# Peeling the first group out of the group loop in a five-engine Gram lower-triangle kernel, with its boundary waits made conditional

A Trainium2 kernel in raw Bass, reviewed for correctness before it was run.

## The reference

~~~python
import numpy as np
import jax
import jax.numpy as jnp
def _softmax(x, axis=-1):
    return jax.nn.softmax(x, axis=axis)
def _gelu(x):
    return jax.nn.gelu(x, approximate=True)
def _silu(x):
    return jax.nn.silu(x)
def _sigmoid(x):
    return jax.nn.sigmoid(x)
def _layernorm(x, axis=-1, eps=1e-05):
    m = jnp.mean(x, axis=axis, keepdims=True)
    v = jnp.var(x, axis=axis, keepdims=True)
    return (x - m) / jnp.sqrt(v + eps)
def _scatter_add(tgt, idx, src, axis=0):
    return tgt.at[idx].add(src)
def _segment_sum(src, seg, n):
    return jax.ops.segment_sum(src, seg, n)
kernel_name = 'mk_rec_standalone_d1_rec_r8_078547'
def setup_inputs(seed: int=0):
    np.random.seed(seed)
    _w = jnp.asarray
    def _rec_inputs():
        import jax
        import jax.numpy as jnp
        _rk = jax.random.key(seed)
        r_inputs = -4.11716e-05 + 1 * jax.random.normal(jax.random.fold_in(_rk, 1), (2048, 64, 256), jnp.float32)
        return r_inputs
    r_inputs = _rec_inputs()
    def _L0_rec_setup():
        import jax, jax.numpy as jnp
        import numpy as np
        B, N, D = (1024, 64, 256)
        key = jax.random.key(seed)
        inputs = jax.random.normal(key, (B, N, D), dtype=jnp.float32)
        return {'inputs': inputs}
    _L0_rec_all = _L0_rec_setup()
    _L0_rec_in = {k: v for k, v in _L0_rec_all.items() if k in ()}
    del _L0_rec_all
    return {'r_inputs': r_inputs}
def reference(r_inputs):
    import jax
    import jax.numpy as jnp
    def _L0_rec_ref(inputs):
        import jax, jax.numpy as jnp
        import numpy as np
        B, N, D = (1024, 64, 256)
        Z = jnp.einsum('bnd,bmd->bnm', inputs, inputs)
        n = inputs.shape[1]
        li, lj = jnp.tril_indices(n, k=-1)
        return Z[:, li, lj]
    y = _L0_rec_ref(r_inputs)
    return y
_drawn_inputs = setup_inputs
def setup_inputs(seed=0):
    import zlib
    import numpy as np
    out = dict(_drawn_inputs(seed))
    spreads = {}
    factors = {}
    for name, (base, spread) in spreads.items():
        noise = np.random.default_rng([zlib.crc32(name.encode()), seed]).standard_normal(out[name].shape)
        drawn = base * np.exp(spread * noise) if base else spread * noise
        out[name] = jnp.asarray(drawn.astype(out[name].dtype))
    for name, factor in factors.items():
        out[name] = (out[name] * factor).astype(out[name].dtype)
    return out
~~~

## The kernel before

This version passed the check below.

~~~python
from contextlib import ExitStack
import concourse.bass as bass
from concourse import mybir
F32 = mybir.dt.float32
NOT_EQUAL = mybir.AluOpType.not_equal
PARTS = 128
HALF = PARTS // 2
BLOCK = 32
def first_column(i):
    return i * (i - 1) // 2
def gram_lower_triangle(nc: bass.Bass, x: bass.AP, y: bass.AP):
    BATCHES, ROWS, DIM = x.shape
    PACKED = y.shape[1]
    SIDES = 2
    RUN = DIM // 2
    KEPT = RUN // 2
    KSTEPS = KEPT // BLOCK
    PAIRS = 8
    SLOTS = PAIRS * (ROWS // BLOCK)
    GROUP_PAIRS = PARTS
    RING = 4
    TILES = GROUP_PAIRS // PAIRS
    QUARTETS = TILES // RING
    GROUPS = BATCHES // (SIDES * GROUP_PAIRS)
    PER_CHUNK = 4
    CHUNKS = ROWS // PER_CHUNK
    CHUNK_BANKS = 4
    CHUNKS_PER_TILE = CHUNKS // RING
    with ExitStack() as stack:
        def sbuf(name, shape):
            return stack.enter_context(nc.sbuf_tensor(name, shape, F32))
        def psum(name, shape):
            return stack.enter_context(nc.psum_tensor(name, shape, F32))
        def semaphore(name):
            return stack.enter_context(nc.semaphore(name))
        x_in = sbuf("x_in", [PARTS, RING, SIDES, SLOTS, RUN])
        x_turned = sbuf("x_turned", [PARTS, RING, SIDES * PAIRS, KSTEPS, ROWS])
        products = sbuf("products", [PARTS, ROWS, GROUP_PAIRS])
        packed_rows = sbuf("packed_rows", [PARTS, SIDES, PACKED])
        identity = sbuf("identity", [PARTS, PARTS])
        product_banks = [psum(f"product_bank{k}", [PARTS, PAIRS, ROWS]) for k in range(RING)]
        unpaired_banks = [psum(f"unpaired_bank{k}", [PARTS, PER_CHUNK, SIDES, ROWS]) for k in range(CHUNK_BANKS)]
        low_loaded = [semaphore(f"low_loaded{k}") for k in range(RING)]
        high_loaded = [semaphore(f"high_loaded{k}") for k in range(RING)]
        crossed = semaphore("crossed")
        turned = semaphore("turned")
        multiplied = semaphore("multiplied")
        kept = semaphore("kept")
        unpaired = semaphore("unpaired")
        packed = semaphore("packed")
        stored = semaphore("stored")
        zeroed = semaphore("zeroed")
        identity_ready = semaphore("identity_ready")
        block = stack.enter_context(nc.Block())
        def walk(engine, quartet):
            quartet(0, 0, None)
            with engine.Fori(0, GROUPS - 1) as group:
                with engine.Fori(1, QUARTETS) as q:
                    quartet(group, q, None)
                quartet(group + 1, 0, group)
            with engine.Fori(1, QUARTETS) as q:
                quartet(GROUPS - 1, q, None)
        def load_tile(engine, side, first, k, loaded):
            for d_half in range(2):
                at = side * HALF + d_half * BLOCK
                source = x[bass.ds(first, PAIRS), :, d_half * RUN:(d_half + 1) * RUN].rearrange(
                    "b (h r) d -> r (b h) d", r=BLOCK)
                engine.dma_start(x_in[at:at + BLOCK, k, side], source).then_inc(loaded[k], 16)
        def loads(engine, side, loaded):
            def quartet(group, q, last_group):
                n = group * QUARTETS + q
                for k in range(RING):
                    if not isinstance(n, int):
                        engine.wait_ge(turned, n * RING + k - RING + 1)
                    first = (group * SIDES + side) * GROUP_PAIRS + (q * RING + k) * PAIRS
                    load_tile(engine, side, first, k, loaded)
            walk(engine, quartet)
        @block.sync
        def _(sync):
            loads(sync, 0, low_loaded)
        @block.gpsimd
        def _(pool):
            nc.gpsimd.memset(identity[:], 0.0).then_inc(zeroed, 1)
            pool.wait_ge(zeroed, 1)
            nc.gpsimd.affine_select(
                out=identity[:], in_=identity[:], compare_op=NOT_EQUAL, fill=1.0, base=0, pattern=[[-1, PARTS]],
                channel_multiplier=1).then_inc(identity_ready, 1)
            loads(pool, 1, high_loaded)
        @block.scalar
        def _(act):
            def cross(n, k):
                act.wait_ge(low_loaded[k], (n + 1) * 32)
                nc.scalar.copy(x_in[HALF:PARTS, k, 0, :, 0:KEPT], x_in[0:HALF, k, 0, :, KEPT:RUN])
                act.wait_ge(high_loaded[k], (n + 1) * 32)
                nc.scalar.copy(x_in[0:HALF, k, 1, :, 0:KEPT], x_in[HALF:PARTS, k, 1, :, KEPT:RUN]).then_inc(crossed, 1)
            def pack(group, chunk):
                act.wait_ge(unpaired, group * CHUNKS + chunk + 1)
                for i in range(max(1, chunk * PER_CHUNK), (chunk + 1) * PER_CHUNK):
                    at = first_column(i)
                    last = nc.scalar.copy(packed_rows[:, :, at:at + i],
                                          unpaired_banks[chunk % CHUNK_BANKS][:, i % PER_CHUNK, :, 0:i])
                last.then_inc(packed, 1)
            def store(group):
                act.wait_ge(packed, (group + 1) * CHUNKS)
                for side in range(SIDES):
                    act.dma_start(y[bass.ds(group * (SIDES * GROUP_PAIRS) + side * GROUP_PAIRS, GROUP_PAIRS), :],
                                  packed_rows[:, side, :]).then_inc(stored, 16)
            def quartet(group, q, last_group):
                n = group * QUARTETS + q
                for k in range(RING):
                    cross(n, k)
                    if last_group is not None:
                        if k == 0:
                            act.wait_ge(stored, last_group * 32)
                        for chunk in range(k * CHUNKS_PER_TILE, (k + 1) * CHUNKS_PER_TILE):
                            pack(last_group, chunk)
                if last_group is not None:
                    store(last_group)
            walk(act, quartet)
            act.wait_ge(stored, (GROUPS - 1) * 32)
            for chunk in range(CHUNKS):
                pack(GROUPS - 1, chunk)
            store(GROUPS - 1)
            act.wait_ge(stored, GROUPS * 32)
        @block.vector
        def _(dve):
            def turn(n, k):
                dve.wait_ge(crossed, n * RING + k + 1)
                if not isinstance(n, int):
                    dve.wait_ge(multiplied, n * RING + k - RING + 1)
                for step in range(KSTEPS):
                    last = nc.vector.transpose(
                        x_turned[:, k, :, step, :],
                        x_in[:, k, :, :, step * BLOCK:(step + 1) * BLOCK].rearrange("p s r c -> p (s r) c"))
                last.then_inc(turned, 1)
            def keep(n, q, k):
                dve.wait_ge(multiplied, n * RING + k + 1)
                nc.vector.tensor_copy(products[:, :, bass.ds(q * (RING * PAIRS) + k * PAIRS, PAIRS)],
                                      product_banks[k][:].rearrange("p b i -> p i b")).then_inc(kept, 1)
            def quartet(group, q, last_group):
                n = group * QUARTETS + q
                for k in range(RING):
                    turn(n, k)
                    if last_group is None and k > 0:
                        keep(n, q, k - 1)
                if last_group is None:
                    keep(n, q, RING - 1)
                else:
                    dve.wait_ge(unpaired, (last_group + 1) * CHUNKS)
                    for k in range(RING):
                        keep(n, q, k)
            walk(dve, quartet)
        @block.tensor
        def _(pe):
            def multiply(n, k):
                pe.wait_ge(turned, n * RING + k + 1)
                if not isinstance(n, int):
                    pe.wait_ge(kept, n * RING + k - RING + 1)
                for pair in range(PAIRS):
                    for step in range(KSTEPS):
                        for side in range(SIDES):
                            rows = x_turned[:, k, side * PAIRS + pair, step, :]
                            last = nc.tensor.matmul(product_banks[k][side * HALF:(side + 1) * HALF, pair, :],
                                                    rows, rows, start=step == 0, stop=step == KSTEPS - 1)
                last.then_inc(multiplied, 1)
            def unpair(group, chunk):
                pe.wait_ge(packed, group * CHUNKS + max(0, chunk - CHUNK_BANKS + 1))
                for i in range(max(1, chunk * PER_CHUNK), (chunk + 1) * PER_CHUNK):
                    last = nc.tensor.transpose(
                        unpaired_banks[chunk % CHUNK_BANKS][:, i % PER_CHUNK].rearrange("p s j -> p (s j)"),
                        products[:, i, :], identity[:])
                last.then_inc(unpaired, 1)
            def quartet(group, q, last_group):
                n = group * QUARTETS + q
                for k in range(RING):
                    multiply(n, k)
                    if last_group is not None:
                        if k == 0:
                            pe.wait_ge(kept, (last_group + 1) * TILES)
                        for chunk in range(k * CHUNKS_PER_TILE, (k + 1) * CHUNKS_PER_TILE):
                            unpair(last_group, chunk)
            pe.wait_ge(identity_ready, 1)
            walk(pe, quartet)
            pe.wait_ge(kept, GROUPS * TILES)
            for chunk in range(CHUNKS):
                unpair(GROUPS - 1, chunk)
def kernel(r_inputs):
    import numpy as np
    from concourse import bacc
    from concourse.bass_utils import run_bass_kernel_spmd
    x = np.ascontiguousarray(r_inputs)
    batches, rows, _ = x.shape
    nc = bacc.Bacc("TRN2", target_bir_lowering=False, num_devices=1)
    x_dram = nc.dram_tensor("x_dram", x.shape, F32, kind="ExternalInput").ap()
    y_dram = nc.dram_tensor("y_dram", (batches, rows * (rows - 1) // 2), F32, kind="ExternalOutput").ap()
    gram_lower_triangle(nc, x_dram, y_dram)
    result = run_bass_kernel_spmd(nc, [{"x_dram": x}], core_ids=[0])
    return result.results[0]["y_dram"]
~~~

## The change

The kernel computes each batch's 64×64 Gram matrix and stores its strict lower triangle, with loads, crossing copies, transposes, matmuls and packing pipelined over a ring of four tiles. The change writes group 0's remaining quartets and the first group boundary, `quartet(1, 0, 0)`, outside the group loop, which now runs from 1. With the group number known as a Python integer there, waits that would be for zero on `stored` and `packed` are left out. The other groups run as before.

~~~diff
--- before.py
+++ after.py
@@ -53,9 +53,12 @@
         identity_ready = semaphore("identity_ready")
         block = stack.enter_context(nc.Block())
         def walk(engine, quartet):
             quartet(0, 0, None)
-            with engine.Fori(0, GROUPS - 1) as group:
+            with engine.Fori(1, QUARTETS) as q:
+                quartet(0, q, None)
+            quartet(1, 0, 0)
+            with engine.Fori(1, GROUPS - 1) as group:
                 with engine.Fori(1, QUARTETS) as q:
                     quartet(group, q, None)
                 quartet(group + 1, 0, group)
             with engine.Fori(1, QUARTETS) as q:
@@ -109,9 +112,9 @@
                 n = group * QUARTETS + q
                 for k in range(RING):
                     cross(n, k)
                     if last_group is not None:
-                        if k == 0:
+                        if k == 0 and not isinstance(last_group, int):
                             act.wait_ge(stored, last_group * 32)
                         for chunk in range(k * CHUNKS_PER_TILE, (k + 1) * CHUNKS_PER_TILE):
                             pack(last_group, chunk)
                 if last_group is not None:
@@ -163,9 +166,10 @@
                             last = nc.tensor.matmul(product_banks[k][side * HALF:(side + 1) * HALF, pair, :],
                                                     rows, rows, start=step == 0, stop=step == KSTEPS - 1)
                 last.then_inc(multiplied, 1)
             def unpair(group, chunk):
-                pe.wait_ge(packed, group * CHUNKS + max(0, chunk - CHUNK_BANKS + 1))
+                if not isinstance(group, int) or group * CHUNKS + chunk >= CHUNK_BANKS:
+                    pe.wait_ge(packed, group * CHUNKS + max(0, chunk - CHUNK_BANKS + 1))
                 for i in range(max(1, chunk * PER_CHUNK), (chunk + 1) * PER_CHUNK):
                     last = nc.tensor.transpose(
                         unpaired_banks[chunk % CHUNK_BANKS][:, i % PER_CHUNK].rearrange("p s j -> p (s j)"),
                         products[:, i, :], identity[:])
~~~

## The check

The check is the build for the chip, then a run in the instruction-level simulator with its race detector on. The run must end, and the outputs must be finite and agree with the reference within bounds. The ways it can end:

A. it passes
B. a data race: two accesses to the same memory (SBUF, PSUM or DRAM) that nothing orders, a PSUM bank conflict among them
C. a semaphore race: a wait that different increments can meet, or an increment or clear that is not ordered with a wait and can change what the wait sees
D. deadlock or hang: instructions wait on each other for ever, whether the build finds the cycle, the simulator stops, or the run times out
E. NaN or inf turns up in an output or on the way
F. wrong values: finite, but they differ from the reference by more than the check allows
G. a read of memory that was never written or still holds another tile's data, or an access out of bounds
H. the build refuses the kernel: no space, an operand or instruction that the hardware rules do not allow, or a check of the builder such as low-precision accumulation
I. the chip stops the program with an error

## The review, before the run

**Trip coverage.** There are 8 groups, 4 quartets per group, and 4 tiles per quartet. The new `walk` runs n=0, then n=1..3, then n=4. Groups 1..6 follow with their boundaries, and then group 7's last three quartets. Each of the 32 quartets runs once, in order, on every engine.

**Deleted waits.** `act.wait_ge(stored, last_group * 32)` is skipped only for `last_group == 0`, where it was a wait for 0. The `packed` wait is skipped only for group 0, chunks 0 to 3, where it was also for 0. From chunk 4 it asks for `packed >= chunk - 3`, which protects the four unpaired banks. The final `unpair(GROUPS - 1, chunk)` keeps every wait. These deletions are safe.

**Meaning of `isinstance(n, int)`.** Three existing waits use this test to mean "first use of the ring". Previously only `quartet(0, 0, None)` gave a Python integer. In `quartet(1, 0, 0)`, `n = 1 * 4 + 0 = 4` is now also an integer, but the ring has been used four times. All three waits disappear at n=4, so each needs another ordering. In `quartet(0, q, None)`, q is a loop value, so those trips keep their waits.

- **`turn(4, k)`** lacks `multiplied >= 13 + k`. DVE finished quartet 3 with `keep(3, 3)`, which waited for `multiplied >= 16`. x_turned is safe.
- **`multiply(4, 0)`** lacks `kept >= 13`. PE waits for `turned >= 17`, which DVE raises only after all keeps of quartet 3 in its in-order stream. For k>0, PE has passed `pe.wait_ge(kept, (last_group + 1) * TILES)`, that is 16. Product banks are safe.
- **`loads` at n=4** lacks `engine.wait_ge(turned, n * RING + k - RING + 1)`, that is 13, 14, 15 and 16 for k=0..3. The last wait on SP and on Pool was at n=3, k=3: `turned >= 12`. That covers turns only through tile (2,3). Nothing else on either queue waits.

**Least trusted place: the loads at n=4.** As soon as `turned` reaches 12, SP and Pool queue the loads of (4,0)..(4,3) into `x_in[..., k, side]`. Those slots still belong to quartet 3.

The new DMA writes are unordered with three things: the DMA writes of (3,k), ACT's `cross(3, k)` reads, and DVE's transposes in `turn(3, k)`. Slot 3 is the clearest case, since (3,3) is issued only a few instructions before (4,3) and may still be in flight. The Trainium skill's DMA page says that sharing a queue does not order two DMAs; only the completion semaphore does.

DMA backlog may make the new data land late enough for values to come out right. A detector that requires an ordering edge still finds none.

**Semaphore consequence.** For quartet 3, ACT waits for `low_loaded[k] >= 128`. With (3,k) and (4,k) both outstanding, four increments of 16 may arrive above 96, and any two can satisfy it. `high_loaded` has the same defect. This is a real semaphore race, but the conflicting DMA writes its memory before its completion increment, so the memory conflict should be reported first.

**Other areas.**
- n=5 resumes with `turned >= 17 + k`, so the gap is one quartet per load queue.
- Skipping waits adds no cycle, and all increment totals are unchanged, so no deadlock appears.
- `packed_rows` reuse is safe: group 1's packing waits for `stored >= 32`, which is both of group 0's stores.
- Layouts, access patterns, PSUM banks, matmul start flags and the identity are untouched from the passing version. SBUF use is about 145 KiB per partition.
- Inputs are finite, so NaN is unlikely.

Chances: A 3%, B 70%, C 19%, D 2%, E 1%, F 3%, G 1%, H 1%, I 0%.

Forecast: B

## The result

The version failed with a data race.

~~~text
RaceCondition: Single-core race (core 0)
WRITE(x_in) without proper synchronization with prior op READ(x_in) which is Activation instruction #25, but this WRITE is only synchronized with Activation instructions through #24. The current op is SDMA packets on HWDGE queue of SP (qSPDynamicHW) engines 0,1,2,3,4,5,6,7,8,9,10,11,12,13,14,15 (#32 on engine 0).
Prior Instruction I-775 : ACT TensorCopy wait:S[low_loaded0]>=R[Activation_tmp_772] out=[dt.float32@x_in_set+1048576:[[16384, 64], [128, 16], [1, 64]]] in=[dt.float32@x_in_set+64:[[16384, 64], [128, 16], [1, 64]]] 
Current Instruction I-133 :  SP DMACopy out=[dt.float32@x_in_set:[[16384, 32], [128, 16], [1, 128]]] in=[dt.float32@x_dram_set+4194304:[[256, 32], [8192, 16], [1, 128]]] queue=qSPDynamicHW mode=Copy oob_is_err=True cce_op=AluOpType.bypass single_packet=False ant_dge_precooked=True  update:S[low_loaded0]+=16
~~~

## The repair

A later version passed the same check. Against the failing version:

~~~diff
--- before.py
+++ after.py
@@ -8,6 +8,8 @@
 BLOCK = 32
 def first_column(i):
     return i * (i - 1) // 2
+def is_zero(value):
+    return isinstance(value, int) and value == 0
 def gram_lower_triangle(nc: bass.Bass, x: bass.AP, y: bass.AP):
     BATCHES, ROWS, DIM = x.shape
     PACKED = y.shape[1]
@@ -73,7 +75,7 @@
             def quartet(group, q, last_group):
                 n = group * QUARTETS + q
                 for k in range(RING):
-                    if not isinstance(n, int):
+                    if not is_zero(n):
                         engine.wait_ge(turned, n * RING + k - RING + 1)
                     first = (group * SIDES + side) * GROUP_PAIRS + (q * RING + k) * PAIRS
                     load_tile(engine, side, first, k, loaded)
@@ -113,7 +115,7 @@
                 for k in range(RING):
                     cross(n, k)
                     if last_group is not None:
-                        if k == 0 and not isinstance(last_group, int):
+                        if k == 0 and not is_zero(last_group):
                             act.wait_ge(stored, last_group * 32)
                         for chunk in range(k * CHUNKS_PER_TILE, (k + 1) * CHUNKS_PER_TILE):
                             pack(last_group, chunk)
@@ -129,7 +131,7 @@
         def _(dve):
             def turn(n, k):
                 dve.wait_ge(crossed, n * RING + k + 1)
-                if not isinstance(n, int):
+                if not is_zero(n):
                     dve.wait_ge(multiplied, n * RING + k - RING + 1)
                 for step in range(KSTEPS):
                     last = nc.vector.transpose(
@@ -157,7 +159,7 @@
         def _(pe):
             def multiply(n, k):
                 pe.wait_ge(turned, n * RING + k + 1)
-                if not isinstance(n, int):
+                if not is_zero(n):
                     pe.wait_ge(kept, n * RING + k - RING + 1)
                 for pair in range(PAIRS):
                     for step in range(KSTEPS):
@@ -167,7 +169,7 @@
                                                     rows, rows, start=step == 0, stop=step == KSTEPS - 1)
                 last.then_inc(multiplied, 1)
             def unpair(group, chunk):
-                if not isinstance(group, int) or group * CHUNKS + chunk >= CHUNK_BANKS:
+                if not is_zero(group) or chunk >= CHUNK_BANKS:
                     pe.wait_ge(packed, group * CHUNKS + max(0, chunk - CHUNK_BANKS + 1))
                 for i in range(max(1, chunk * PER_CHUNK), (chunk + 1) * PER_CHUNK):
                     last = nc.tensor.transpose(
~~~

## Which parts matter

Each of these was run through the same check:

- only the part of the repair at lines 11 to 11 (from `def gram_lower_triangle(nc: bass.Bass, x: bass.AP, y: bass.AP):`) of the failing version: failed with a data race, as before
- the repair without its part at lines 76 to 76 (from `if not isinstance(n, int):`) of the failing version: failed with a data race, as before
- the repair without its part at lines 116 to 116 (from `if k == 0 and not isinstance(last_group, int):`) of the failing version: passed the check
- the repair without its part at lines 132 to 132 (from `if not isinstance(n, int):`) of the failing version: passed the check
- the repair without its part at lines 160 to 160 (from `if not isinstance(n, int):`) of the failing version: passed the check
- the repair without its part at lines 170 to 170 (from `if not isinstance(group, int) or group * CHUNKS + chunk >= CHUNK_BANKS`) of the failing version: passed the check

## Why

The peeled trip `quartet(1, 0, 0)` gives the load engines a Python integer, `n = 1 * 4 + 0 = 4`. In `loads`, the guard `if not isinstance(n, int):` stood for "the ring has not been used yet". Before the change this held, because only `quartet(0, 0, None)` made `n` an integer. At n=4 it is false, so `engine.wait_ge(turned, n * RING + k - RING + 1)` is not emitted. That wait would have been for 13, 14, 15 and 16.

The message can be placed by arithmetic:

- **The write.** The source offset is 4194304. One batch is 64 * 256 = 16384 elements, so this is batch 256. `first` is 256 for group 1, side 0, q=0, k=0. The destination starts at offset 0 of x_in. The write is therefore the load of tile (4,0), low side, `d_half` 0, on SP's queue.
- **The read.** I-775 reads x_in from column 64 over 64 partitions and writes from offset 1048576 = 64 * 16384. It waits on `low_loaded0`. That is the first copy of `cross(n, 0)`. With two copies per tile, counted from one, #25 is the first copy of tile (3,0), and #24 is the second copy of tile (2,3).
- **The missing edge.** SP's last wait was at n=3, k=3: `turned >= 12`. `turn(2, 3)` had waited for `crossed >= 12`, so SP is ordered after 12 crossings, which are 24 copies. The message says exactly that: "only synchronized with Activation instructions through #24".

Both accesses cover partitions 0..31, columns 64..127 of slot 0, and nothing orders them.

The repair replaces the type test by `is_zero`, and the part at line 76, `if not is_zero(n):` in `loads`, removes the fault. It restores `turned >= 13 + k` at n=4. `turn(3, k)` makes the increment that reaches 13 + k. It does so after `crossed` shows both copies of `cross(3, k)` complete, and those copies waited for both sides' loads. The new DMA is then ordered after every earlier use of its slot. This is a cure, not a silenced check. The runs agree: the repair without line 76 fails with a data race, and the helper alone at line 11, which nothing then calls, fails too.

The other parts are not needed, since the repair passes without each one taken singly:

- **Lines 116 and 170** change no emitted instruction. At line 116 the only integer `last_group` is 0. At line 170 the integer groups are 0 and 7, and both forms give the same answer for every chunk.
- **Lines 132 and 160** put back real waits at n=4, but other edges already imply them. `keep(3, 3)` waited for `multiplied >= 16`. PE's `turned >= 17` comes after quartet 3's keeps in DVE's order. For k above 0, PE has already waited for `kept >= 16`.

The helper with line 76 alone, leaving out all four other parts together, was not run; by the code above it should pass.

Not settled: whether the simulated outputs of the failing version were wrong, and whether the checker would also have reported a semaphore race on `low_loaded` or `high_loaded`. The output shown holds one report. The high side on Pool's queue has the same missing wait, but no message names it.

## On a chip

It can do harm on a chip: the load of tile (4,k) may overwrite slot k while ACT or DVE still reads tile (3,k), giving wrong values without an error. This rests on the code and on the Trainium skill's page "DMA: Bandwidth & Descriptors", which says that two DMAs on one queue are not ordered, and that two in-flight DMAs sharing a semaphore can let a wait pass before the earlier data has landed. How often the timing would expose it is not shown.

## The review in hindsight

The review named the fault and chose the right letter. The deciding step was to ask what `isinstance(n, int)` had meant before the change, and to note that `quartet(1, 0, 0)` now makes `n` the integer 4 after four uses of the ring. It then followed each of the three dropped waits separately instead of treating them alike.

It found other edges for `turn` and `multiply`, and none for `loads`, where "The last wait on SP and on Pool was at n=3, k=3: `turned >= 12`." The part runs confirm that split: lines 132 and 160 can each be left out, line 76 cannot. The same figure explains the message, since 12 crossings are 24 ACT copies.

It called slot 3 the clearest case, while the tool reported slot 0, the first of the four unguarded slots in code order. This does not touch the argument. Its claim of a semaphore race beside the memory race follows from the counts, but no run shown reports one.

## What to carry to other kernels

When a loop trip is peeled so that an index becomes a Python constant, find every guard that tests the type of the index and ask whether it really means "first use". For each wait that disappears, compute its value and look for another edge that implies it: here two of the three ring waits were redundant and one was the only protection of its buffer. Engines that only issue loads deserve the closest look, because they may have no other wait. A shared DMA queue is no substitute for a completion semaphore when the later DMA reads or writes bytes that the earlier one writes.
